# A change to a kernel

A Trainium2 kernel in raw Bass. Each change is traced through the code before it is run; then its result is given, and at the end why.

## The inputs

The reference program's inputs, by name, type and shape:

~~~text
x: float32 [2, 512, 128]
cond_256: float32 [2, 32]
L0_cond_rms_w: float32 [128]
L0_cond_wg_W: float32 [128, 8]
L0_cond_wg_b: float32 [8]
L0_cond_gg_W: float32 [32, 8]
L0_cond_gg_b: float32 [8]
L0_cond_W1: float32 [8, 128, 256]
L0_cond_b1: float32 [8, 256]
L0_cond_W2: float32 [8, 256, 256]
L0_cond_b2: float32 [8, 256]
L0_cond_W3: float32 [8, 256, 128]
L0_cond_b3: float32 [8, 128]
L0_ffn_q_w: float32 [128, 128]
L0_ffn_q_b: float32 [128]
L0_ffn_k_w: float32 [128, 64]
L0_ffn_k_b: float32 [64]
L0_ffn_v_w: float32 [128, 64]
L0_ffn_v_b: float32 [64]
L0_ffn_o_w: float32 [128, 128]
L0_ffn_o_b: float32 [128]
L0_ffn_router_w: float32 [128, 8]
L0_ffn_router_b: float32 [8]
L0_ffn_w1: float32 [8, 128, 256]
L0_ffn_b1: float32 [8, 256]
L0_ffn_w2: float32 [8, 256, 128]
L0_ffn_b2: float32 [8, 128]
L1_cond_Wqkv: float32 [384, 128]
L1_cond_bqkv: float32 [384]
L1_cond_Wout: float32 [128, 128]
L1_cond_bout: float32 [128]
L1_cond_Wc1: float32 [128, 160]
L1_cond_bc1: float32 [128]
L1_cond_Wc2: float32 [16, 128]
L1_cond_bc2: float32 [16]
L1_cond_We1: float32 [128, 32]
L1_cond_be1: float32 [128]
L1_cond_We2: float32 [128, 128]
L1_cond_be2: float32 [128]
L1_cond_ln_g: float32 [128]
L1_cond_ln_b: float32 [128]
L1_ffn_router_w: float32 [16, 128]
L1_ffn_router_b: float32 [16]
L1_ffn_w1: float32 [16, 128, 512]
L1_ffn_b1: float32 [16, 512]
L1_ffn_w2: float32 [16, 512, 128]
L1_ffn_b2: float32 [16, 128]
~~~

## The kernel

This version passes the check below. Parts that the changes do not touch are left out, as marked.

~~~python
import concourse.bass as bass
from concourse import mybir
from contextlib import ExitStack
P = 128
B, S, D = 2, 512, 128
TPB = S // P
NT = B * TPB
EA, MA = 8, 256
EB, MB = 8, 256
EC, MC = 16, 512
CAP = 160
WA = 4 * MA + 4
GA = ((1, 4), (4, 8))
NTA = tuple(2 * (b - a) + EA - 1 for a, b in GA)
# ... lines 15 to 17 left out
RING, YRING = 6, 4
# ... lines 19 to 22 left out
H = 16
HPG = 4
NG = H // HPG
SL = 32
VW = 16
HD = (4, 8)
# ... lines 29 to 31 left out
ON_CHIP = tuple((L, G) for L in range(2) for G in (0, 1, 2, 4))
NSEL = 3
WB = 4 * MB // 2 + 2
# ... lines 35 to 42 stand in the diff
LATE = [("wqk0", P), ("bqk0", 1), ("wv0", H * HD[0]), ("bv0", H * HD[0]), ("wo0", P), ("bo0", 1),
        ("rb_w", EB), ("rb_b", EB), ("b2b", P),
        ("wq1", P), ("wk1", P), ("wv1", P), ("bq1", 1), ("bk1", 1), ("bv1", P),
# ... lines 46 to 49 left out
def places(fields):
    at, out = 0, {}
# ... lines 52 to 57 left out
def build(nc, x_tok_d, xT_d, early_d, late_d, sel_d, wa_d, wb_d, wc_d, out_d):
# ... lines 59 to 61 left out
    with ctx:
# ... lines 63 to 84 left out
        sel0 = sb("sel0", [P, NSEL, 4, P], F32R)
# ... lines 86 to 88 left out
        wb = f32_at["wb"][:, :].rearrange("p (e n) -> p e n", e=EB)
        wc_late = f32_at["wc_late"][:, :].rearrange("p (e n) -> p e n", e=EC // 2)
        wc = [wa[:, e, 0:2 * MC] if e < EC // 2 else wc_late[:, e - EC // 2, :] for e in range(EC)]
        ident_r = sb("ident_r", [P, P], F32R)
# ... lines 93 to 106 left out
        work = f32_at["work"]
# ... lines 108 to 111 left out
        OT, aoT, tT = work[:, 3072:3584], work[:, 3584:4096], work[:, 4096:4608]
        h1_a = work[:, 1024:1792].rearrange("p (i c s) -> p i c s", i=3, c=2)
        y_a = work[:, 1792:2304].rearrange("p (i d) -> p i d", i=YRING)
# ... lines 115 to 121 left out
        wb_ring = wa_space[:, 0:RINGB * WB].rearrange("p (r n) -> p r n", r=RINGB)
# ... lines 123 to 127 left out
        xTb = work[:, 0:1024].rearrange("p (i s) -> p i s", i=8)
# ... lines 129 to 133 left out
        kL = sb("kL", [P, S], F32R)
        NV = B * TPB * H * VW
        v_c = sb("v_c", [P, NV + S])
        vaug = v_c[:, 0:NV].rearrange("p (b t h v) -> p b t h v", b=B, t=TPB, h=H)
        cT = v_c[:, NV:NV + S]
        Kp = sb("Kp", [P, 3, HPG, S], F32R)
        Ks = sb("Ks", [P, 2, S])
        over = cT[:, 0:32].rearrange("p (e t) -> p e t", e=EA)
        tiles_of, first_at = cT[:, 32:40], cT[:, 40:48]
        below = cT[:, 64:128].rearrange("p (e f) -> p e f", e=EA)
        rank = cT[:, 128:160].rearrange("p (t e) -> p t e", t=TPB)
        picked = cT[:, 160:224].rearrange("p (k t e) -> p k t e", k=2, t=TPB)
        ends, expert_f = cT[0:1, 224:232], cT[0:1, 232:248]
        past = cT[0:1, 256:384].rearrange("p (i e) -> p i e", e=EA)
        Qs = sb("Qs", [P, 3, S], F32R)
# ... lines 149 to 155 stand in the diff
            return xp1[q][:, 0:n, :] if g == 1 else (xp0 if g == 0 else xp_b[g - 2])[:, 4 * q:4 * q + n, :]
        rden = sb("rden", [P, TPB, HPG])
# ... lines 158 to 167 left out
        coh = sb("coh", [P, TPB, H])
        coh2 = sb("coh2", [P, B, TPB, H])
        vsum = sb("vsum", [B, B, P])
# ... lines 171 to 194 left out
        taken = {s: sem("taken_" + s) for s in SLOTS}
        def ps(s):
            a, b = SLOTS[s]
            return PS[:, a, :] if b == a + 1 else PS[:, a:b, :]
# ... lines 199 to 208 left out
        dve_chain = sem("dve_chain")
        oha_ready, put_a_ready, ring_set = sem("oha_ready"), sem("put_a_ready"), sem("ring_set")
        x_put, y_got = ([sem(f"{n}{g}") for g in range(4)] for n in ("x_rows_put", "y_rows_got"))
        xp_in = [[sem(f"xp_in{g}_{q}") for q in range(TPB)] for g in range(4)]
        y_out = [sem(f"y_rows_out{r}") for r in range(YRING)]
        c0_ready, keys_clear, keys_set = sem("c0_ready"), sem("keys_clear"), sem("keys_set")
        x_clear = [sem(f"x_rows_clear{g}") for g in range(2)]
        c1_ready = sem("c1_ready")
# ... lines 217 to 236 left out
        filled_at = {}
        def wait_full(eng, key):
            s, n = filled_at[key]
            eng.wait_ge(full[s], n)
            return ps(s)
        def wait_taken(eng, key):
            s, n = filled_at[key]
            eng.wait_ge(taken[s], n)
        NGB = B * NG
        STEPS = NGB * TPB
        def maxima_at(i, place):
            n = 3 if i in (TPB - 1, TPB) else 2
            first = 2 * (i + TPB + 1) + (0 if i < TPB else 1 if i == TPB else 2)
# ... lines 250 to 291 stand in the diff
                  (S1 + 5, 1): [("xp", 1, 2)], (S1 + 9, 1): [("xp", 1, 3)],
                  (12, 2): [("weightsT_a", 0)], (13, 2): [("bias_a", 0)], (14, 2): [("weightsT_a", 1)],
# ... lines 294 to 314 left out
        def xp_at(g, i):
            return 4 * ((TPB * g + i // 4) % 2) + i % 4
# ... lines 317 to 335 left out
        def _(pe):
            fills = {s: 0 for s in SLOTS}
            mm = nc.tensor.matmul
            def claim(key, s):
                if fills[s]:
                    pe.wait_ge(taken[s], fills[s])
                fills[s] += 1
                filled_at[key] = (s, fills[s])
                return ps(s)
            def filled(last, key):
                last.then_inc(full[filled_at[key][0]], 1)
            in_turn = {"on": False, "n": 0}
            def spot(usual):
                if not in_turn["on"]:
                    return usual
                in_turn["n"] += 1
                return ("m0", "m1", "mi")[in_turn["n"] % 3]
            def transposes(key, s, tiles, n=P, k=P):
                p = claim(key, s)
                for i, t in enumerate(tiles):
                    last = nc.tensor.transpose(p[0:n, i * P:i * P + k] if k == P else p[0:n, i * k:(i + 1) * k],
                                               t, ident[0:k, 0:k])
                filled(last, key)
            def warm(n, s):
                for _ in range(n):
                    mm(ps(s), ident_r[:, :], Kp[:, 0, 0, :], start=True, stop=True)
            def keep_warm(n):
                pe.wait_ge(taken["m0"], fills["m0"])
                for _ in range(n):
                    mm(ps("m0"), Qs[:, 0, 0:P], Kp[:, 0, 0, :], start=True, stop=True)
# ... lines 366 to 383 left out
            def attention(L):
# ... lines 385 to 389 left out
                def qk(b, i):
# ... lines 391 to 400 left out
                def tanh(b):
# ... lines 402 to 414 left out
                def stack(G, i):
# ... lines 416 to 419 left out
                    w, at, key = (2, 0)[i], G % NG, (L, "stack", G, i)
# ... lines 421 to 441 left out
                def place_maxima(G):
                    pe.wait_ge(MP_ready, L * NGB + G + 1)
# ... lines 444 to 449 left out
                def scores(i, jp):
                    G, kt = divmod(i, TPB)
# ... lines 452 to 459 left out
                def values(i):
                    G, kt = divmod(i, TPB)
                    b, g = divmod(G, NG)
                    if kt == 0:
                        claim((L, "pv", G), "pv")
                        wait_taken(pe, (L, "v", b))
                    p = ps("pv")
                    for jp in range(2):
# ... lines 468 to 474 stand in the diff
                    else:
                        filled(last, (L, "pv", G))
                def turn(G):
                    wait_taken(pe, (L, "pv", G))
                    transposes((L, "o", G), spot("mi"), [OT[:, q * P:(q + 1) * P] for q in range(TPB)])
                def aoT_(b):
# ... lines 481 to 485 left out
                    wait_taken(pe, (L, "o", (b + 1) * NG - 1))
# ... lines 487 to 490 left out
                def proj(b):
                    wait_taken(pe, (L, "aoT", b))
# ... lines 493 to 501 left out
                def mrow(b):
                    wait_taken(pe, ("mla", b))
                    transposes(("mrow", b), spot("m0"), [mlaT[:, (b * TPB + t) * P:(b * TPB + t + 1) * P] for t in range(TPB)])
                def logits(b):
# ... lines 506 to 514 left out
                def count(b):
# ... lines 516 to 523 left out
                    filled(last, ("count", b))
                def job(name, *at):
                    if name in ("stackK", "stackQ"):
# ... lines 527 to 533 stand in the diff
                         "maxT": place_maxima, "aoT": aoT_, "proj": proj}[name](*at)
# ... lines 535 to 540 stand in the diff
                            maxima(*m)
                        for k in jobs(L, i, 0):
                            job(*k)
                        if i:
                            values(i - 1)
                        for m in maxima_at(i, 1):
# ... lines 547 to 554 stand in the diff
                        keep_warm(4)
                        aoT_(B - 1)
                        keep_warm(3)
                        proj(B - 1)
# ... lines 559 to 567 left out
                mm(ps("p5")[:, 0:P], ident, ident, start=True, stop=True)
            pe.wait_ge(xT_in, 16)
            def a_h1(n):
# ... lines 571 to 574 left out
                else:
                    pe.wait_ge(ring_set, n - S0 + 1)
                    wait_taken(pe, ("xp", g, i // 4))
# ... lines 578 to 597 left out
            def count_a(g):
                pe.wait_ge(consts_b, 2)
                pe.wait_ge(oha_ready, g + 1)
                p = claim(("acount", g), spot("mi"))[:, 0:(TPB + 1) * EA].rearrange("p (t e) -> p t e", e=EA)
                mm(p, before_b[:, :], oha[:, g % 2, :, :], start=True, stop=False)
                for u in range(1, TPB + 1):
                    last = mm(p[:, u:, :], ones_b[:, :], oha[:, g % 2, 0:TPB + 1 - u, :], start=False, stop=(u == TPB))
# ... lines 605 to 612 stand in the diff
            def bias(kind, b, rows):
                wait_taken(pe, (kind, "cwT", b))
                p = claim((kind, "bias", b), "pv" if kind == "a" else spot("mi"))
# ... lines 616 to 623 left out
            first = attention(0)
# ... lines 625 to 634 left out
            for n in range(NIA + 2):
# ... lines 636 to 644 left out
                    a_h1(n + 2)
                for k in a_jobs.get((n, 2), []):
# ... lines 647 to 689 stand in the diff
            keep_warm(60)
            def turned(kind, q, src, n):
                tiles = 4 if kind == "pk" else 2
                transposes((kind, q), ("pv", "mi")[n % 2], [src[tiles * q + i] for i in range(tiles)])
# ... lines 694 to 727 left out
        def _(act):
            A = nc.scalar.activation
# ... lines 730 to 746 left out
            A(rstd[:, :], ssq[:, :], ACT.Sqrt).then_inc(sd_done, 1)
            def a_h1(n):
# ... lines 749 to 753 left out
                last.then_inc(taken[filled_at["a1", n][0]], 1)
            def a_h2(n):
# ... lines 756 to 761 left out
                last.then_inc(taken[filled_at["a2", n][0]], 1)
            def a_out(n):
                p = wait_full(act, ("a3", n))[:, 0:P]
                if n < EA:
                    A(y_dense[:, n, :], p, ACT.Copy).then_inc(taken["m0"], 1)
                else:
                    s = n - S0
                    if s >= YRING:
                        act.wait_ge(y_out[s % YRING], 16 * (s // YRING))
                    A(y_a[:, s % YRING, :], p, ACT.Copy).then_inc(taken["m0"], 1)
            def gates_a():
                act.wait_ge(shifted, 1)
                A(pr[:, :, 0:EA], lg[:, :, 0:EA], ACT.Exp).then_inc(expd, 1)
            def xp(g, q):
                p = wait_full(act, ("xp", g, q))
# ... lines 777 to 782 stand in the diff
                    A(cT, p, ACT.Copy).then_inc(taken[filled_at[(L, "cT", b)][0]], 1)
                def qk(b, i):
                    p = wait_full(act, (L, "qk", b, i))
# ... lines 786 to 788 left out
                    A(hi[:, :], p, ACT.Identity, bias=la("bqk0" if L == 0 else ("bq1", "bk1")[i])).then_inc(H_done, 1)
                def tanh(b):
                    p = wait_full(act, ("tanh", b))
                    A(tT, p, ACT.Tanh, bias=bc1c[:, b:b + 1]).then_inc(taken[filled_at[("tanh", b)][0]], 1)
                def coh_(b):
                    wait_taken(act, ("coh", b))
                    A(coh[:, :, :], coh2[:, b, :, :], ACT.Exp, scale=-1.0).then_inc(coh_e, 1)
                def stackK(G, half):
# ... lines 797 to 799 left out
                    if (L, G) in PLACED:
                        n = PLACED.index((L, G))
                        act.wait_ge(Kp_set, HPG * (n - 1))
                        A(Ks[:, n % 2, :], p, ACT.Identity, bias=la("minus")).then_inc(taken[filled_at[(L, "stack", G, 0)][0]], 1)
# ... lines 804 to 807 left out
                    if half:
                        last.then_inc(taken[filled_at[(L, "stack", G, 0)][0]], 1)
                def stackQ(G):
                    p = wait_full(act, (L, "stack", G, 1))
                    A(Qs[:, G % 3, :], p, ACT.Copy).then_inc(taken[filled_at[(L, "stack", G, 1)][0]], 1)
                def shifted_queries(G):
                    p = wait_full(act, (L, "mT", G))
                    A(Qm[:, G % 2, :], p, ACT.Copy).then_inc(taken[filled_at[(L, "mT", G)][0]], 1)
                def exps(i, jp):
                    G, kt = divmod(i, TPB)
# ... lines 818 to 825 stand in the diff
                def aoT_(b):
                    p = wait_full(act, (L, "aoT", b))
                    A(aoT, p, ACT.Copy).then_inc(taken[filled_at[(L, "aoT", b)][0]], 1)
                def proj(b):
                    if L == 0:
                        p = wait_full(act, ("mla", b))
                        A(mlaT[:, b * S:(b + 1) * S], p, ACT.Identity, bias=la("bo0")).then_inc(taken[filled_at[("mla", b)][0]], 1)
                    else:
                        p = wait_full(act, ("yT", b))
                        A(yT[:, b * S:(b + 1) * S], p, ACT.Identity, bias=la("bout_col")).then_inc(taken[filled_at[("yT", b)][0]], 1)
                def gates_b(b):
                    act.wait_ge(shifted, 1 + b + 1)
                    T = slice(b * TPB, (b + 1) * TPB)
                    A(pr[:, T, 0:EB], lg[:, T, 0:EB], ACT.Exp).then_inc(expd, 1)
                def mrow(b):
                    p = wait_full(act, ("mrow", b))
                    if b:
                        act.wait_ge(x_put[2], 16 * 2 * TPB)
                    A(mla_rows.rearrange("p t d -> p (t d)"), p, ACT.Copy).then_inc(taken[filled_at["mrow", b][0]], 1)
                def count(b):
                    act.wait_ge(gdiff, b + 1)
                    T = slice(b * TPB, (b + 1) * TPB)
                    A(gate[:, 1, T], gden[:, T], ACT.Exp).then_inc(gexp, 1)
                def job(name, *at):
                    if name in ("stackK", "stackK2"):
                        stackK(at[0], int(name == "stackK2"))
                    elif name in ("cT", "qk", "tanh", "coh", "stackQ", "maxT", "aoT", "proj", "mrow", "gates_b", "count", "xp"):
                        {"mrow": mrow, "gates_b": gates_b, "xp": xp, "count": count, "cT": cT_, "qk": qk, "tanh": tanh, "coh": coh_,
# ... lines 854 to 859 stand in the diff
                            job(*k)
                        if i and i % TPB == 0:
# ... lines 862 to 869 left out
            first = attention(0)
# ... lines 871 to 879 left out
            for n in range(NIA + 2):
# ... lines 881 to 890 left out
                        act.wait_ge(wa_in[n + 2], 16)
                    a_h1(n + 2)
# ... lines 893 to 915 stand in the diff
                p = wait_full(act, ("c1", e))
                if e >= 2:
                    wait_full(act, ("c2", e - 2))
                for c in range(FC):
                    o = LATE_AT["b1c"][0] + FC * e + c
                    last = A(hC[:, e % 2, c, :], p[:, c // 2, (c % 2) * CAP:(c % 2 + 1) * CAP], ACT.Gelu,
                             bias=late[:, o:o + 1])
                last.then_inc(taken[f"s{e % 2}"], 1)
            for kind, k in c_steps:
                if kind == "h1":
                    c_h1(k)
                elif kind != "out" and k % 2:
# ... lines 928 to 933 left out
                    A(to, p, ACT.Copy).then_inc(taken[filled_at[(kind, k)][0]], 1)
        @block.vector
        def _(dve):
# ... lines 937 to 958 left out
            V.tensor_copy(ident_r[:, :], ident).then_inc(consts_r, 1)
            V.tensor_copy(before_b[:, :], ea("before")).then_inc(consts_b, 1)
# ... lines 961 to 965 left out
            pv = p[:, 0:B * EA].rearrange("p (b e) -> p b e", b=B)
            V.tensor_tensor(gbias[:, :, :], pv, ea("gg_b").unsqueeze(1).to_broadcast([P, B, EA]),
                            ALU.add).then_inc(taken["mi"], 1)
            dve.wait_ge(taken["mi"], 1)
# ... lines 970 to 975 left out
            pv = p[:, 0:NT * EA].rearrange("p (t e) -> p t e", e=EA)
            V.tensor_tensor(lg[:, :, 0:EA], pv, wide(rstd[:, :], EA), ALU.mult).then_inc(taken["m0"], 1)
            dve.wait_ge(taken["m0"], 1)
# ... lines 979 to 982 left out
            def experts_a(g):
                T = range(g * TPB, (g + 1) * TPB)
                top2(EA, lg, T)
                a = GA[g][0]
                V.tensor_tensor(oha[:, g, a - g * TPB:TPB, :], oh[:, 0, a:T[-1] + 1, 0:EA], oh[:, 1, a:T[-1] + 1, 0:EA],
                                ALU.add).then_inc(oha_ready, 1)
            def places_a(g):
                T = slice(g % 2 * TPB, (g % 2 + 1) * TPB)
                p = wait_full(dve, ("acount", g))[:, 0:(TPB + 1) * EA].rearrange("p (t e) -> p t e", e=EA)
                link(V.tensor_tensor(over[:, :, :], wide(p[:, TPB, :], TPB),
                                     ea("steps").unsqueeze(1).to_broadcast([P, EA, TPB]), ALU.is_gt))
                link(V.reduce_sum(tiles_of[:, :], over[:, :, :], AX.X))
                link(V.tensor_tensor(below[:, :, :], tiles_of[:, :].unsqueeze(1).to_broadcast([P, EA, EA]),
                                     ea("lower").rearrange("p (e f) -> p e f", e=EA), ALU.mult))
                link(V.reduce_sum(first_at[:, :], below[:, :, :], AX.X))
                V.tensor_tensor(rank[:, :, :], p[:, 0:TPB, :], first_at[:, :].unsqueeze(1).to_broadcast([P, TPB, EA]),
                                ALU.add).then_inc(taken[filled_at["acount", g][0]], 1)
# ... lines 1000 to 1016 left out
            def ring(s, e):
                if s >= RING:
                    wait_full(dve, ("a3", S0 + s - RING))
                V.tensor_copy(wa_ring[:, s % RING, :], wa[:, bass.ds(e, 1), :].rearrange("p a n -> p (a n)")
                              ).then_inc(ring_set, 1)
            def expert_b(m):
                b, i = divmod(m, NTB)
                return dve.value_load(expert_of[0:1, b, i:i + 1], min_val=0, max_val=EB - 1)
            def ring_b(m, e):
                if m >= RINGB:
# ... lines 1027 to 1032 stand in the diff
                link(V.reduce_sum(rsm[:, T], pr[:, T, 0:EB], AX.X))
                link(V.reciprocal(rsm[:, T], rsm[:, T]))
                link(V.tensor_tensor(pr[:, T, 0:2], pr[:, T, 0:2], wide(rsm[:, T], 2), ALU.mult))
# ... lines 1036 to 1044 left out
            def sum_b(b, part):
# ... lines 1046 to 1056 left out
                else:
                    last.then_inc(c1_ready, 1)
# ... lines 1059 to 1071 left out
            def sum_a(g, part):
# ... lines 1073 to 1108 left out
            def weightsT(kind, b):
                p = wait_full(dve, (kind, "cwT", b))
                V.tensor_copy(cwT[:, :], p[0:EA, :]).then_inc(taken[filled_at[(kind, "cwT", b)][0]], 1)
            def bias(kind, b, acc):
# ... lines 1113 to 1115 left out
                    V.tensor_copy(a, p).then_inc(taken[filled_at[(kind, "bias", b)][0]], 1)
                else:
                    dve.wait_ge(x_cond_set, 1)
                    V.tensor_tensor(a, a, p, ALU.add).then_inc(taken[filled_at[(kind, "bias", b)][0]], 1)
# ... lines 1120 to 1130 left out
                    V.tensor_copy(fpT[:, :], p[:, 0:B]).then_inc(taken["mi"], 1)
# ... lines 1132 to 1144 left out
            def attention(L):
                hd = HD[L]
                def qk(b, i):
# ... lines 1148 to 1150 left out
                    bias = la("bqk0" if L == 0 else ("bq1", "bk1")[i])
# ... lines 1152 to 1183 left out
                def place(G):
# ... lines 1185 to 1211 left out
                def logits(b):
# ... lines 1213 to 1258 left out
                def job(name, *at):
# ... lines 1260 to 1263 left out
                    elif name in ("logits", "count", "weightsT", "bias", "qk", "v", "coh", "vsum", "turn", "y", "sum_a", "sum_b",
                                  "count_a", "gates_b", "ring"):
                        {"sum_b": sum_b, "count_a": places_a, "gates_b": gates_b, "ring": lambda m: ring_b(m, expert_b(m)), "y": y_, "logits": logits, "count": count, "weightsT": lambda b: weightsT("b", b),
                         "bias": lambda b: bias("b", b, x1), "qk": qk, "v": v, "coh": coh_, "vsum": vsum_,
                         "sum_a": sum_a, "turn": norm}[name](*at)
# ... lines 1269 to 1274 stand in the diff
                            maxima(*m)
                        for k in jobs(L, i, 0):
                            job(*k)
# ... lines 1278 to 1286 left out
            first = attention(0)
# ... lines 1288 to 1294 left out
            following = expert(RING)
            for n in range(EA, NIA + 2):
# ... lines 1297 to 1303 left out
                if RING <= s < sum(NTA) - 1:
                    following = expert(s + 1)
                for k in a_jobs.get((n, 1), []) + a_jobs.get((n, 2), []):
                    a_job(*k)
# ... lines 1308 to 1332 stand in the diff
            for kind, k in c_steps:
                if kind == "out":
# ... lines 1335 to 1341 left out
                if kind in ("pk", "eo") and k % 2 == 0:
# ... lines 1343 to 1348 left out
                    V.tensor_copy(to, p).then_inc(taken[filled_at[(kind, k)][0]], 1)
# ... lines 1350 to 1359 left out
        def _(sp):
# ... lines 1361 to 1373 left out
            def rows_in(g):
                sp.wait_ge(x_put[g], 16 * 2 * (GA[g][1] - GA[g][0] if g < 2 else TPB))
                for q in range(TPB):
                    n = min(4 * q + 4, NTG[g])
                    sp.dma_start(xp_tok(g, q), x_put_d[g].rearrange("(t p) d -> p t d", p=P)[:, 4 * q:n, :]
                                 ).then_inc(xp_in[g][q], 16)
# ... lines 1380 to 1388 left out
            def parts(L, b):
                first = HPG * min(G % NG for l, G in LOADED if (l, G // NG) == (L, b))
# ... lines 1391 to 1403 left out
            def stacks(L, G):
# ... lines 1405 to 1414 left out
                elif L:
                    wait_taken(sp, (0, "mT", NGB - 3 + (G - NGB) % 3))
# ... lines 1417 to 1421 left out
            def results(g):
                for i in range(NTA[g]):
                    n = (S0, S1)[g] + i
                    wait_taken(sp, ("a3", n))
                    sp.dma_start(y_put_d[g][i * P:(i + 1) * P, :], y_a[:, (n - S0) % YRING, :]
                                 ).then_inc(y_out[(n - S0) % YRING], 16)
# ... lines 1428 to 1443 left out
            def results_b(b):
                for i in range(NTB):
                    m = b * NTB + i
# ... lines 1447 to 1457 stand in the diff
            sp.wait_ge(c1_ready, B)
            for q in (0, 1):
# ... lines 1460 to 1466 stand in the diff
                sp.dma_start(pk_tok[:, 4 * q:4 * q + 4, :],
                             packed_d.rearrange("(t p) c -> p t c", p=P)[:, 4 * q:4 * q + 4, :]).then_inc(pk_in[q], 16)
# ... lines 1469 to 1478 left out
        def _(pool):
            blank = ao[:, :, :].rearrange("p t d -> p (t d)")
            nc.gpsimd.memset(blank[:, 0:D], 0.0).then_inc(zero_ready, 1)
            nc.gpsimd.memset(blank[:, D:ROW], float(2 * NPAIR)).then_inc(zero_ready, 1)
# ... lines 1483 to 1487 left out
            nc.gpsimd.memset(vaug[:, :, :, :, :], 0.0).then_inc(pool_clear, 1)
            pool.wait_ge(pool_clear, 1)
            nc.gpsimd.memset(vaug[:, :, :, :, HD[0]:HD[0] + 1], 1.0).then_inc(clear0, 1)
# ... lines 1491 to 1505 left out
            def place_keys(L, groups):
                for G in groups:
                    n = PLACED.index((L, G))
                    if (L, G) in LOADED:
                        loads = sum(1 for at in LOADED[:LOADED.index((L, G)) + 1] if PLACED.index(at) % 2 == n % 2)
                        pool.wait_ge(keys_in[n % 2], STACK_IN * loads)
                    else:
                        wait_taken(pool, (L, "stack", G, 0))
                    if G >= 3:
                        wait_full(pool, (L, "s", TPB * (G - 3) + TPB - 1, 1))
                    elif L:
                        wait_full(pool, (0, "s", TPB * (NGB - 3 + (G - NGB) % 3) + TPB - 1, 1))
                    for j in range(HPG):
                        rows = slice(SL * j, SL * (j + 1))
                        nc.gpsimd.tensor_copy(Kp[rows, G % 3, j, :], Ks[rows, n % 2, :]).then_inc(Kp_set, 1)
                        pool.wait_ge(Kp_set, HPG * n + j + 1)
# ... lines 1522 to 1534 left out
            pool.wait_ge(keys_set, 2 + HPG)
# ... lines 1536 to 1542 left out
            def rows_out(b):
                pool.wait_ge(put_a_ready, 2 + b + 1)
                wait_taken(pool, ("mrow", b))
# ... lines 1546 to 1554 left out
            def results_back(b):
                for r in range(YRING):
                    pool.wait_ge(y_out[r], 16 * len(range(r, sum(NTG[:2 + b + 1]), YRING)))
                for t in range(b * TPB, (b + 1) * TPB):
                    rows_back(2 + b, t)
            rows_out(0)
# ... lines 1561 to 1574 stand in the diff
                nc.gpsimd.tensor_copy(to_pack[:, 1, T, 0:D], y[:, T, :]).then_inc(pack_ready, 1)
                pool.wait_ge(put_ready, b + 1)
# ... lines 1577 to 1646 left out
    for at, (L, G) in enumerate((L, G) for L in range(2) for G in range(NSEL)):
# ... lines 1648 to 1678 left out
~~~

## The check

Each version is built for the chip and then run in the instruction-level simulator with its race detector on. The run must end, and the outputs must be finite and agree with the reference within bounds. A version can fail by a data race, a semaphore race, a deadlock, NaN or inf, wrong values, a read of memory that it has not written, or a refusal by the build. The simulator fills memory that was never written with NaN and refuses most reads of bytes that still belong to an earlier tile.

## Change 1, to the kernel above

~~~diff
--- before.py
+++ after.py
@@ -35,8 +35,8 @@
 NTB = 2 * TPB + EB - 1
 NTG = NTA + (NTB, NTB)
 RINGB = 6
-GAP_B = 8
-LOOPS_B = 2 * NTB + GAP_B + 2
+BURST = (28, 4)
+MOVED = 20
 EARLY = [("wg", EA), ("rms", 1), ("gg", EA), ("cond_rep", B * P), ("wg_b", EA), ("gg_b", EA),
          ("b3a", P), ("cond", B), ("iota", EC), ("ident", P),
          ("steps", TPB), ("lower", EA * EA), ("tile_at", EC), ("before", P)]
@@ -149,7 +149,9 @@
         Qm = sb("Qm", [P, 2, S], F32R)
         mx = sb("mx", [P, 2, TPB, HPG])
         MP = sb("MP", [P, TPB, HPG, SL], F32R)
-        E4 = wc_late[:, 0:4, :].rearrange("p a (b c) -> p a b c", b=2)
+        E4 = [t[:, 0:4 * 2 * S].rearrange("p (a b c) -> p a b c", a=4, b=2) for t in (f32_at["wc_late"], f32_at["wb"])]
+        def exps_at(L, i):
+            return E4[L == 1 and i >= MOVED]
         xp1 = [t.bitcast(F32).rearrange("p (t d) -> p t d", d=D) for t in (kH[:, :], kL[:, :], Qm[:, 0, :], Qm[:, 1, :])]
         def xp_tok(g, q):
             n = min(4 * q + 4, NTG[g]) - 4 * q
@@ -250,42 +252,37 @@
             return [divmod(h, 2) for h in (range(first, first + 1) if place == 0 else range(first + 1, first + n))]
         PARTS_OUT, STACK_IN = 16 * 6, 16 * HPG
         LOADED = [(L, G) for L in range(2) for G in range(NGB) if (L, G) not in ON_CHIP]
-        PLACED = sorted(LOADED + [(0, 4), (1, 1), (1, 2), (1, 4)])
+        PLACED = sorted(LOADED + [(0, 4), (1, 2), (1, 4)])
         def queries_at(L, G):
             return STACK_IN * sum(1 for at in LOADED[:LOADED.index((L, G)) + 1] if at[1] % 3 == G % 3)
         def jobs(L, i, place):
             G, kt = divmod(i, TPB)
             if place == 0:
+                turn_at = 1 if (L, G) == (0, NG) else 2
                 return ({1: [("stackQ", 2)], 4: [("sum_a", 1, 0)], 8: [("stackQ", 4)]},
-                        {4: [("sum_b", 1, 0)], 9: [("stackQ", 4)]})[L].get(i, []) + {2: [("turn", G - 1)] * (G > 0),
-                                                                  3: [("maxT", G + 1)] * (G + 1 < NGB)}.get(kt, [])
+                        {6: [("sum_b", 1, 0)], 7: [("cT", 1)], 9: [("stackQ", 4)]})[L].get(i, []) \
+                    + [("turn", G - 1)] * (G > 0 and kt == turn_at) + [("maxT", G + 1)] * (kt == 3 and G + 1 < NGB)
             out = ({4: [("sum_a", 1, 1)], 5: [("cT", 1)], 6: [("qk", 1, 0)], 7: [("stackK", 4)], 9: [("v", 1)]},
-                   {1: [("vsum", 0)], 4: [("sum_b", 1, 1)], 5: [("cT", 1)], 6: [("qk", 1, 0)], 7: [("qk", 1, 1)],
-                    8: [("stackK", 4)], 10: [("tanh", 1)], 11: [("coh", 1)], 13: [("v", 1)], 14: [("vsum", 1)]})[L].get(i, [])
+                   {0: [("gates_b", 1)], 1: [("vsum", 0), ("ring", NTB), ("ring", NTB + 1)],
+                    2: [("weightsT", 1), ("ring", NTB + 2), ("ring", NTB + 3)],
+                    3: [("bias", 1), ("ring", NTB + 4), ("ring", NTB + 5)],
+                    6: [("sum_b", 1, 1)], 7: [("qk", 1, 0)], 8: [("qk", 1, 1)], 9: [("stackK", 4)],
+                    11: [("tanh", 1)], 12: [("coh", 1)], 14: [("v", 1)], 15: [("vsum", 1)]})[L].get(i, [])
             mid = NG * TPB
-            out += ({mid + 3: [("aoT", 0)], mid + 4: [("proj", 0)], mid + 5: [("mrow", 0), ("logits", 0)],
-                     mid + 7: [("count_a", 2)], mid + 9: [("gates_b", 0)], mid + 12: [("weightsT", 0), ("ring", 0), ("ring", 1)],
-                     mid + 13: [("bias", 0), ("ring", 2), ("ring", 3)], mid + 14: [("ring", 4), ("ring", 5)]},
+            out += ({mid + 2: [("aoT", 0)], mid + 3: [("proj", 0)], mid + 4: [("mrow", 0), ("logits", 0)],
+                     mid + 5: [("count_a", 2)], mid + 7: [("gates_b", 0)], mid + 8: [("ring", 0), ("ring", 1)],
+                     mid + 9: [("ring", 2), ("ring", 3)], mid + 10: [("ring", 4), ("ring", 5)],
+                     mid + 13: [("weightsT", 0)], mid + 14: [("bias", 0)]},
                     {mid + 5: [("aoT", 0)], mid + 6: [("proj", 0)], mid + 9: [("y", 0)],
                      STEPS - 6: [("logits", 0)], STEPS - 4: [("count", 0)]})[L].get(i, [])
             return out
-        LATE_B = {(1, 0): [("turn", NGB - 1)], (2, 1): [("aoT", B - 1)], (4, 0): [("proj", B - 1)],
-                  (5, 0): [("mrow", B - 1), ("logits", B - 1)], (8, 0): [("count_a", 3)], (11, 0): [("gates_b", B - 1)],
-                  (12, 0): [("weightsT", B - 1)], (13, 0): [("bias", B - 1)]}
-        XP_B = {(2, 1): [("xp", 2, 1)], (6, 1): [("xp", 2, 2)], (10, 1): [("xp", 2, 3)], (22, 2): [("xp", 3, 0)],
-                (24, 1): [("xp", 3, 1)], (28, 1): [("xp", 3, 2)], (32, 1): [("xp", 3, 3)]}
-        NEXT_B = {(16, 2): [("sum_b", 0, None), ("cT", 0)], (17, 2): [("qk", 0, 0)], (18, 0): [("qk", 0, 1)],
-                  (19, 0): [("stackK", 0), ("stackK2", 0)], (19, 2): [("stackQ", 0), ("stackK", 1)],
-                  (20, 0): [("stackQ", 1), ("v", 0)], (20, 2): [("max", 0, 0), ("max", 0, 1)],
-                  (21, 0): [("stackK", 2)], (21, 2): [("max", 1, 0), ("max", 1, 1)],
-                  (22, 0): [("stackQ", 2)], (24, 2): [("max", 2, 0), ("max", 2, 1)],
-                  (26, 0): [("max", 3, 0), ("max", 3, 1)], (28, 2): [("place", 0), ("max", TPB, 0)],
-                  (30, 2): [("maxT", 0), ("max", TPB, 1)], (38, 0): [("tanh", 0)], (38, 2): [("coh", 0)]}
-        def fill_jobs(n, place):
-            at = (n, place)
-            return [(0, k) for k in LATE_B.get(at, [])] + [(0, k) for k in XP_B.get(at, [])] + [(1, k) for k in NEXT_B.get(at, [])]
-        def item_b(n):
-            return n if 0 <= n < NTB else n - GAP_B if NTB + GAP_B <= n < 2 * NTB + GAP_B else None
+        FILL = [(0, "turn", NGB - 1), (0, "aoT", 1), (0, "proj", 1), (0, "mrow", 1), (0, "logits", 1), (0, "warm", 12),
+                (1, "sum_b", 0, None), (1, "cT", 0), (0, "warm", 4), (1, "qk", 0, 0), (0, "count_a", 3), (1, "qk", 0, 1),
+                (0, "warm", 6), (1, "stackK", 0), (1, "stackK2", 0), (1, "stackQ", 0), (1, "v", 0), (1, "max", 0, 0), (1, "max", 0, 1),
+                (1, "stackK", 1), (1, "stackK2", 1), (1, "max", 1, 0), (1, "max", 1, 1), (1, "stackQ", 1), (1, "tanh", 0),
+                (1, "max", 2, 0), (1, "max", 2, 1), (1, "stackK", 2), (1, "max", 3, 0), (1, "max", 3, 1), (1, "stackQ", 2),
+                (1, "place", 0), (1, "max", TPB, 0), (1, "coh", 0), (1, "maxT", 0), (1, "max", TPB, 1)]
+        XP_AT = {5: 2, 9: 3}
         a_jobs = {(1, 0): [("count_a", 0)], (3, 2): [("count_a", 1)], (5, 2): [("gates_a",)],
                   (S0 - 2, 1): [("xp", 0, 0)], (S0 + 1, 1): [("xp", 0, 1)], (S0 + 5, 1): [("xp", 0, 2)],
                   (S0 + 9, 1): [("xp", 0, 3)], (S1 - 3, 0): [("xp", 1, 0)], (S1 + 1, 1): [("xp", 1, 1)],
@@ -468,7 +465,7 @@
                         wait_taken(pe, (L, "s", i, jp))
                     for j in range(HPG):
                         r = 2 * (i % 2) + j // 2
-                        last = mm(p[SL * j:SL * j + VW, :], vaug[:, b, kt, g * HPG + j, :], E4[:, r, j % 2, :],
+                        last = mm(p[SL * j:SL * j + VW, :], vaug[:, b, kt, g * HPG + j, :], exps_at(L, i)[:, r, j % 2, :],
                                   start=(kt == 0), stop=(kt == TPB - 1), tile_position=(0, SL * j))
                     if kt < TPB - 1:
                         last.then_inc(pv_read, 1)
@@ -527,7 +524,7 @@
                         stack(at[0], ("stackK", "stackQ").index(name))
                     elif name == "max":
                         maxima(*at)
-                    elif name not in ("stackK2", "place", "sum_a", "sum_b", "gates_b", "ring"):
+                    elif name not in ("stackK2", "place", "sum_a", "sum_b", "gates_b", "ring", "warm"):
                         {"y": y_, "logits": logits, "count": count, "weightsT": lambda b: weightsT("b", b),
                          "bias": lambda b: bias("b", b, la("b2b")), "cT": cT_, "qk": qk, "v": v, "tanh": tanh,
                          "coh": coh_, "vsum": vsum_, "turn": turn, "mrow": mrow, "count_a": count_a, "xp": xp,
@@ -535,6 +532,10 @@
                 def main():
                     in_turn["on"] = True
                     for i in range(STEPS):
+                        if i == BURST[L]:
+                            for jp in range(2):
+                                wait_taken(pe, (L, "s", i - 1, jp))
+                            sorted_b(L)
                         scores(i, 0)
                         scores(i, 1)
                         for m in maxima_at(i, 0):
@@ -547,8 +548,8 @@
                             maxima(*m)
                         for k in jobs(L, i, 1):
                             job(*k)
-                    in_turn["on"] = False
                     if L == 1:
+                        in_turn["on"] = False
                         values(STEPS - 1)
                         keep_warm(3)
                         turn(NGB - 1)
@@ -605,8 +606,39 @@
                 filled(last, ("acount", g))
             def xp(g, q):
                 pe.wait_ge(xp_in[g][q], 16)
-                transposes(("xp", g, q), "mi" if g < 2 else ("m0", "m1")[q % 2],
+                transposes(("xp", g, q), spot("mi"),
                            [xp_tok(g, q)[:, t, :] for t in range(min(4 * q + 4, NTG[g]) - 4 * q)])
+            def b_h1(m):
+                g, i = 2 + m // NTB, m % NTB
+                pe.wait_ge(ring_set, sum(NTA) + m + 1)
+                wait_taken(pe, ("xp", g, i // 4))
+                p, w = claim(("b1", m), ("p2", "p3")[m % 2]), wb_ring[:, m % RINGB, :]
+                for c in range(2):
+                    last = mm(p[:, c * P:(c + 1) * P], w[:, c * P:(c + 1) * P], xTb[:, xp_at(g, i), :], start=True, stop=True)
+                filled(last, ("b1", m))
+            def b_out(m):
+                wait_taken(pe, ("b1", m))
+                p, w = claim(("b2", m), ("p4", "p5")[m % 2]), wb_ring[:, m % RINGB, :]
+                for k in range(2):
+                    o = MB + k * P
+                    last = mm(p[:, 0:P], h1_a[:, m % 3, k, :], w[:, o:o + P], start=(k == 0), stop=(k == 1))
+                filled(last, ("b2", m))
+            def sorted_b(b):
+                for q in (0, 1):
+                    xp(2 + b, q)
+                for n in range(NTB + 2):
+                    if n >= 2:
+                        b_out(b * NTB + n - 2)
+                    if n in XP_AT:
+                        xp(2 + b, XP_AT[n])
+                    if n < NTB:
+                        b_h1(b * NTB + n)
+                for n in (NTB - 2, NTB - 1):
+                    wait_taken(pe, ("b2", b * NTB + n))
+            def fill_warm(n):
+                wait_taken(pe, (0, "pv", NGB - 1))
+                for _ in range(n):
+                    mm(ps("pv"), ident_r[:, :], sel0[:, 0, :, :].rearrange("p w s -> p (w s)"), start=True, stop=True)
             def weightsT(kind, b):
                 pe.wait_ge(cw_ready, (b + 1) if kind == "a" else B + b + 1)
                 transposes((kind, "cwT", b), spot("mi"), [cw[:, b * TPB + t, :] for t in range(TPB)], n=EA)
@@ -647,43 +679,13 @@
                     a_job(*k)
                     warm(WARM_A.get((n, k[0]), 0), "p3")
             first["main"]()
-            def b_h1(m):
-                g, i = 2 + m // NTB, m % NTB
-                pe.wait_ge(ring_set, sum(NTA) + m + 1)
-                wait_taken(pe, ("xp", g, i // 4))
-                p, w = claim(("b1", m), ("p2", "p3")[m % 2]), wb_ring[:, m % RINGB, :]
-                for c in range(2):
-                    last = mm(p[:, c * P:(c + 1) * P], w[:, c * P:(c + 1) * P], xTb[:, xp_at(g, i), :], start=True, stop=True)
-                filled(last, ("b1", m))
-            def b_out(m):
-                wait_taken(pe, ("b1", m))
-                p, w = claim(("b2", m), ("p4", "p5")[m % 2]), wb_ring[:, m % RINGB, :]
-                for k in range(2):
-                    o = MB + k * P
-                    last = mm(p[:, 0:P], h1_a[:, m % 3, k, :], w[:, o:o + P], start=(k == 0), stop=(k == 1))
-                filled(last, ("b2", m))
             second = attention(1)
-            def fill_job(L, name, *at):
-                if name == "max":
-                    at = (*at, ("m1", "pv"))
-                (first, second)[L]["job"](name, *at)
             first["values"](STEPS - 1)
-            xp(2, 0)
-            for n in range(LOOPS_B):
-                for L, k in fill_jobs(n, 0):
-                    fill_job(L, *k)
-                if item_b(n - 2) is not None:
-                    b_out(item_b(n - 2))
-                for L, k in fill_jobs(n, 1):
-                    fill_job(L, *k)
-                if n == NTB + 1:
-                    keep_warm(20)
-                if item_b(n) is not None:
-                    b_h1(item_b(n))
-                for L, k in fill_jobs(n, 2):
-                    fill_job(L, *k)
-            for m in (2 * NTB - 2, 2 * NTB - 1):
-                wait_taken(pe, ("b2", m))
+            for L, name, *at in FILL:
+                if name == "warm":
+                    fill_warm(*at)
+                else:
+                    (first, second)[L]["job"](name, *at)
             second["main"]()
             second["job"]("logits", 1)
             second["job"]("count", 1)
@@ -777,6 +779,20 @@
                 n, a = min(4 * q + 4, NTG[g]) - 4 * q, xp_at(g, 4 * q)
                 to = (xpT if g < 2 else xTb)[:, a:a + n, :].rearrange("p i s -> p (i s)")
                 A(to, p[:, 0:n * P], ACT.Copy).then_inc(taken[filled_at["xp", g, q][0]], 1)
+            def b_h1(m):
+                p, w = wait_full(act, ("b1", m)), wb_ring[:, m % RINGB, :]
+                if m >= 3:
+                    wait_full(act, ("b2", m - 3))
+                for c in range(2):
+                    last = A(h1_a[:, m % 3, c, :], p[:, c * P:(c + 1) * P], ACT.Gelu, bias=w[:, 2 * MB + c:2 * MB + c + 1])
+                last.then_inc(taken[filled_at["b1", m][0]], 1)
+            def sorted_b(b):
+                for q in (0, 1):
+                    xp(2 + b, q)
+                for n in range(NTB):
+                    if n in XP_AT:
+                        xp(2 + b, XP_AT[n])
+                    b_h1(b * NTB + n)
             def attention(L):
                 def cT_(b):
                     p = wait_full(act, (L, "cT", b))
@@ -818,8 +834,10 @@
                     if jp == 0 and kt != 1 and i:
                         Gu, ku = divmod(i - 2, TPB)
                         act.wait_ge(pv_read, (L * NGB + Gu) * (TPB - 1) + ku + 1)
+                    if (L, i, jp) == (1, MOVED, 0):
+                        act.wait_ge(c1_ready, B)
                     p = wait_full(act, (L, "s", i, jp))
-                    A(E4[:, 2 * (i % 2) + jp, :, :], p, ACT.Exp, scale=float(HD[L]) ** -0.5).then_inc(taken[f"s{jp}"], 1)
+                    A(exps_at(L, i)[:, 2 * (i % 2) + jp, :, :], p, ACT.Exp, scale=float(HD[L]) ** -0.5).then_inc(taken[f"s{jp}"], 1)
                 def take_values(G):
                     p = wait_full(act, (L, "pv", G))
                     A(OT, p, ACT.Copy).then_inc(taken["pv"], 1)
@@ -854,6 +872,8 @@
                          "stackQ": stackQ, "maxT": shifted_queries, "aoT": aoT_, "proj": proj}[name](*at)
                 def main():
                     for i in range(STEPS):
+                        if i == BURST[L]:
+                            sorted_b(L)
                         exps(i, 0)
                         exps(i, 1)
                         for k in jobs(L, i, 0):
@@ -893,23 +913,10 @@
                 for k in a_jobs.get((n, 2), []):
                     a_job(*k)
             first["main"]()
-            def b_h1(m):
-                p, w = wait_full(act, ("b1", m)), wb_ring[:, m % RINGB, :]
-                if m >= 3:
-                    wait_full(act, ("b2", m - 3))
-                for c in range(2):
-                    last = A(h1_a[:, m % 3, c, :], p[:, c * P:(c + 1) * P], ACT.Gelu, bias=w[:, 2 * MB + c:2 * MB + c + 1])
-                last.then_inc(taken[filled_at["b1", m][0]], 1)
             second = attention(1)
             first["take_values"](NGB - 1)
-            xp(2, 0)
-            for n in range(LOOPS_B):
-                for L, k in fill_jobs(n, 0) + fill_jobs(n, 1):
-                    (first, second)[L]["job"](*k)
-                if item_b(n) is not None:
-                    b_h1(item_b(n))
-                for L, k in fill_jobs(n, 2):
-                    (first, second)[L]["job"](*k)
+            for L, *job in FILL:
+                (first, second)[L]["job"](*job)
             second["main"]()
             second["job"]("count", 1)
             def c_h1(e):
@@ -1027,6 +1034,16 @@
                     wait_full(dve, ("b2", m - RINGB))
                 V.tensor_copy(wb_ring[:, m % RINGB, :], wb[:, bass.ds(e, 1), :].rearrange("p a n -> p (a n)")
                               ).then_inc(ring_set, 1)
+            def sorted_b(b):
+                for n in range(NTB):
+                    m, more = b * NTB + n, n + RINGB < NTB
+                    if more:
+                        following = expert_b(m + RINGB)
+                    p, s = wait_full(dve, ("b2", m)), sum(NTA) + m
+                    dve.wait_ge(y_out[s % YRING], 16 * (s // YRING))
+                    V.tensor_copy(y_a[:, s % YRING, :], p[:, 0:P]).then_inc(taken[filled_at["b2", m][0]], 1)
+                    if more:
+                        ring_b(m + RINGB, following)
             def gates_b(b):
                 T = slice(b * TPB, (b + 1) * TPB)
                 dve.wait_ge(expd, 1 + b + 1)
@@ -1269,6 +1286,8 @@
                 def main():
                     for i in range(STEPS):
                         G, kt = divmod(i, TPB)
+                        if i == BURST[L]:
+                            sorted_b(L)
                         if kt == TPB - 2 and 0 < G < NGB - 1:
                             place(G + 1)
                         for m in maxima_at(i, 0):
@@ -1308,25 +1327,10 @@
             dve.wait_ge(wb_in, 16 * EB)
             first["main"]()
             second = attention(1)
-            for n in range(LOOPS_B):
-                for L, k in fill_jobs(n, 0):
-                    (first, second)[L]["job"](*k)
-                m = item_b(n - 2)
-                if m is not None:
-                    more = m + RINGB < NTB * (m // NTB + 1)
-                    if more:
-                        following = expert_b(m + RINGB)
-                    p, s = wait_full(dve, ("b2", m)), sum(NTA) + m
-                    dve.wait_ge(y_out[s % YRING], 16 * (s // YRING))
-                    V.tensor_copy(y_a[:, s % YRING, :], p[:, 0:P]).then_inc(taken[filled_at["b2", m][0]], 1)
-                    if more:
-                        ring_b(m + RINGB, following)
-                if n == NTB + 1:
-                    for m in range(NTB, NTB + RINGB):
-                        ring_b(m, expert_b(m))
+            for L, *job in FILL:
+                (first, second)[L]["job"](*job)
+                if job[0] == "turn":
                     V.memset(vaug[:, :, :, :, HD[1]:HD[1] + 1], 1.0)
-                for L, k in fill_jobs(n, 1) + fill_jobs(n, 2):
-                    (first, second)[L]["job"](*k)
             second["main"]()
             second["job"]("logits", 1)
             second["job"]("count", 1)
@@ -1447,11 +1451,12 @@
                     s = sum(NTA) + m
                     wait_taken(sp, ("b2", m))
                     sp.dma_start(y_put_d[2 + b][i * P:(i + 1) * P, :], y_a[:, s % YRING, :]).then_inc(y_out[s % YRING], 16)
-            for b in range(B):
-                rows_in(2 + b)
-                results_b(b)
+            rows_in(2)
+            results_b(0)
             parts(1, 0)
             stacks(1, 3)
+            rows_in(3)
+            results_b(1)
             parts(1, 1)
             for G in range(5, NGB):
                 stacks(1, G)
@@ -1460,7 +1465,7 @@
                 sp.dma_start(wa[:, 4 * q:4 * q + 4, 0:2 * MC], wc_d[:, 4 * q:4 * q + 4, :]).then_inc(wc_in[q], 16)
             wait_taken(sp, (1, "stack", 4, 1))
             sp.dma_start(wc_late[:, 4:8, :], wc_d[:, 12:16, :]).then_inc(wc_in[3], 16)
-            wait_taken(sp, (1, "pv", B * NG - 1))
+            wait_taken(sp, (1, "pv", (MOVED - 1) // TPB))
             sp.dma_start(wc_late[:, 0:4, :], wc_d[:, 8:12, :]).then_inc(wc_in[2], 16)
             sp.wait_ge(putted, 16 * 2 * NT)
             for q in range(NQ):
@@ -1561,14 +1566,14 @@
             results_back(0)
             rows_out(1)
             pool.wait_ge(x_put[3], 16 * 2 * TPB)
-            place_keys(1, [1, 2])
+            place_keys(1, [2, 3])
             results_back(1)
             pool.wait_ge(zeroed, ZEROED)
             pool.wait_ge(y_got[3], 16 * 2 * TPB)
             nc.gpsimd.tensor_copy(to_pack[:, :, :, D], la("pair").rearrange("p (k t) -> p k t", k=2)
                                   ).then_inc(pack_ready, 1)
             pool.wait_ge(pack_ready, 1)
-            place_keys(1, range(3, NGB))
+            place_keys(1, range(4, NGB))
             for b in range(B):
                 T = slice(b * TPB, (b + 1) * TPB)
                 wait_taken(pool, ("y", b))
~~~

### Trace

1. Hunks in order.
- Constants: `GAP_B`/`LOOPS_B` go; `BURST=(28,4)` and `MOVED=20` come.
- `E4` becomes two views, over `wc_late` and `wb`.
- Schedule: `PLACED` loses (1,1); `jobs` is retimed; `FILL` and `XP_AT` replace `LATE_B`/`XP_B`/`NEXT_B`.
- PE: `values` uses `exps_at`; `main` calls `sorted_b`; `in_turn` stays on between layers; `xp` rotates m0/m1/mi; `fill_warm` is new on bank pv.
- ACT: `b_h1` moves, `sorted_b` is new, and a `c1_ready` wait appears at (1,20,0).
- DVE: `sorted_b` is new; the `vaug` memset now follows job "turn".
- SP: `parts(1,0)` and `stacks(1,3)` precede `rows_in(3)`; the last wc load waits on pv group 4.
- Pool: `place_keys(1,[2,3])`, then `range(4,NGB)`.

2. Sizes. NTB = 2·4+8−1 = 15, NGB = 8, STEPS = 32. The `wb` view takes 4·2·512 = 4096 columns; `wb` holds 8·WB = 8·514 = 4112. It fits. Each `[:, r, j % 2, :]` is 512 columns, one bank of moving data.

3. Does Exp overwrite `wb` while ring copies still read it? Its readers are the DVE `ring_b` copies; the last are inside `sorted_b(1)` at L=1 step 4. ACT at step 20 does `act.wait_ge(c1_ready, B)`. The second increment comes from `sum_b(1, ...)` at step 6, later on the same DVE queue. Each ring copy was also consumed by `b_h1` behind `ring_set`, and its result went through `y_out` to batch 1's gather. Closed.

4. Is `wc_late[:, 0:4]` loaded too early? Steps 0..19 use that view and `values(19)` ends group 4. SP waits `(1, "pv", (MOVED - 1) // TPB)` = group 4, whose fill covers those matmuls. Closed.

5. PSUM in the burst. `b_h1` and `b_out` use p2..p5. If these alias s0/s1 (the table is left out), PE first runs `wait_taken(pe, (L, "s", i - 1, jp))` for both halves, i.e. step 27 or step 3. At the end, `b_out` has waited every b1 taken, and the closing loop waits b2 of m=13 and 14 (28 and 29 in the second burst). `scores` then meets free banks.

6. Trips of `sorted_b(0)`. xp quarters 0 and 1 fill xTb slots 0–3 and 4–7. At n=5, quarter 2 rewrites 0–3; ACT has already done `b_h1(4)`, whose full wait means PE finished items 0–3. At n=9, quarter 3 rewrites 4–7 after item 8. Item 8 waits for quarter 2, issued at n=5. On DVE, m=0 waits b2 and refills ring slot 0 with item 6; m=8 refills item 14; m=9..14 refill none. Batch 1's items 15..20 come as "ring" jobs at steps 1–3, before the burst at 4. Counts agree.

7. Key placement. PLACED is (0,3)…(0,7) at 0–4, then (1,2)=5, (1,3)=6, (1,4)=7. ACT for (1,2) waits Kp_set ≥ 16. (1,1) is now written directly and has its `stackK2` in FILL. Pool's (1,2) waits L=0 step 4·5+3 = 23, the last user of slot 2. Pool's (1,3) waits L=1 step 3, before the burst. Group 4 follows `results_back(1)`, fed by that burst, and its first maxima come at step 10. No cycle appears in the printed waits.

8. Is `rows_in(3)` blocked by SP's earlier `stacks(1,3)`? Its keys and queries need batch-0 projections, and slot reuse needs group 0's mT; all are FILL jobs. The remaining lines of `stacks` are left out. No cycle shows.

9. `fill_warm` writes pv after `wait_taken(pe, (0, "pv", NGB - 1))`, and the next pv claim is PE's own `values`. It reads `ident_r` and `sel0`, both F32R. Any later reload of `sel0` is in left-out lines.

10. The `vaug` memset follows DVE's turn of group 7. PE's turn waited for pv taken, so `values(31)` has finished reading `vaug`. Closed.

11. Does reordering FILL break an alias? The scratch of `places_a` lives inside `cT`:
`over = cT[:, 0:32]...`, `tiles_of, first_at = cT[:, 32:40], cT[:, 40:48]`, `below = cT[:, 64:128]`, `rank = cT[:, 128:160]`.
ACT's `cT_` writes the whole buffer: `A(cT, p, ACT.Copy)`. The old schedule had `(8, 0): [("count_a", 3)]` and `(16, 2): [("sum_b", 0, None), ("cT", 0)]`, so the scratch was dead before cT was filled. The new order is:
`(1, "cT", 0), (0, "warm", 4), (1, "qk", 0, 0), (0, "count_a", 3), (1, "qk", 0, 1)`, with `(1, "v", 0)` further on.
DVE therefore writes `over` and the rest onto layer 1's filled cT.

12. Who still reads cT then? The PE bodies of `qk` and `v` are left out. Their operand is inferred: every schedule puts `cT` before `qk` and `v` of the same batch. On that reading, rows 0–159 of the free axis are replaced before `qk(0,1)` or `v(0)` finishes with them.

13. Is there any order between them? `places_a(3)` starts with `wait_full(dve, ("acount", g))`. PE fills acount after `qk(0,0)`, and the Trainium skill's TensorE page says matmuls complete in program order, so `qk(0,0)` is safe. `qk(0,1)` comes next on PE. Its claim rotates among three banks, so it waits on an older fill, not acount's taken. Nothing printed makes PE wait for the DVE scratch, or DVE wait for `qk(0,1)`. The skill's overview says unsynchronised access by two engines to one memory is a real hazard, which is this case: DVE write against PE read of cT.

14. Is layer 0 hit likewise? There cT(1) is at step 5, v(1) at step 9 and count_a(2) at step 21, so those are apart. In layer 1 the main loop has no count_a and cT(1) is at step 7. Only the FILL placement clashes.

15. Weighing. The burst, ring, E4 move and key slots close on printed lines. The clash on cT in FILL is the first fault met and exists on every schedule: `qk(0,1)` and the `places_a(3)` writes are unordered, and wrong values would follow in layer 1's keys or values. With the race detector on, a data race is the expected first report. The remaining doubt is the unseen operand of `qk`.

Verdict before the run: it fails with a data race (chance of passing: 12 in 100).

### Result

The version failed with a data race.

~~~text
RaceCondition: Single-core race (core 0)
WRITE(v_c) without proper synchronization with prior op READ(v_c) which is PE instruction #1021, but this WRITE is only synchronized with PE instructions through #1020.
Prior Instruction I-1833 :  PE Matmult wait:S[taken_m1]>=59 out=[dt.float32@PS_set+512:[[4096, 128], [1, 512]]] in=[dt.float32@v_c_set+2048:[[2560, 128], [1, 512]], dt.float32@late_set+658:[[3000, 128], [1, 128]]] start_tensor_calc=True stop_tensor_calc=True tile_size=(128, 128) tile_position=(0, 0)  update:S[full_m1]++1
Current Instruction I-5951 : DVE TensorTensor wait:S[full_m0]>=86 out=[dt.float32@v_c_set+2048:[[2560, 128], [1, 32]]] in=[dt.float32@PS_set+32:[[4096, 128], [1, 8], [0, 4]], dt.float32@early_set+563:[[775, 128], [0, 8], [1, 4]]] op=AluOpType.is_gt  update:S[dve_chain]++1
~~~

## Trying a fix

Steps 11 to 13 found it: DVE I-5951 is the `is_gt` write of `over` over cT's first 32 columns, synchronized through PE #1020, while PE #1021 (I-1833) reads cT. `count_a` 3 must precede `sum_b`, so that cT is filled after its scratch is dead.

~~~diff
--- before.py
+++ after.py
@@ -278,5 +278,5 @@
             return out
         FILL = [(0, "turn", NGB - 1), (0, "aoT", 1), (0, "proj", 1), (0, "mrow", 1), (0, "logits", 1), (0, "warm", 12),
-                (1, "sum_b", 0, None), (1, "cT", 0), (0, "warm", 4), (1, "qk", 0, 0), (0, "count_a", 3), (1, "qk", 0, 1),
+                (0, "count_a", 3), (1, "sum_b", 0, None), (1, "cT", 0), (0, "warm", 4), (1, "qk", 0, 0), (1, "qk", 0, 1),
                 (0, "warm", 6), (1, "stackK", 0), (1, "stackK2", 0), (1, "stackQ", 0), (1, "v", 0), (1, "max", 0, 0), (1, "max", 0, 1),
                 (1, "stackK", 1), (1, "stackK2", 1), (1, "max", 1, 0), (1, "max", 1, 1), (1, "stackQ", 1), (1, "tanh", 0),
~~~

`places_a(3)` now precedes `sum_b` on DVE, as before the change. The cT product likely waits for that sum, which would order ACT's cT write after the scratch. `logits` 1 still precedes `count_a`, so `oha_ready` can be met. PE's bank rotation shifts, but consumers follow `filled_at`. The main risk is a second fault hidden in left-out lines, such as a reload of `sel0`, the bursts' banks or the new key slots. Chance of passing: 66 in 100.

The patched version passed the check.

The pass confirms that with `count_a` 3 ahead of `sum_b` no unordered access to cT is left; it was not run on a chip. The patch cures the fault and gives up only the place of `count_a` between the two `qk` jobs. "`count_a` 3 must precede `sum_b`" is too strong: a place after the last job that reads this cT, before the next fill, would also keep the two apart. Which job reads it last is in left-out lines (the PE bodies of `v` and of `tanh`, which follows `v` in `FILL`), and no such place was run. The forecast's ordering through the sum rests on left-out lines.

## Why change 1 failed

The deciding rule, from the message and the skill's overview, is that two engines touching the same bytes, at least one of them writing, need a semaphore between them. Before change 1 the alias was the same, but the scratch job stood ahead of `sum_b` and `cT` in the schedule, so its values were dead when cT was filled. A chip could be harmed: cT, which this matmul reads, is overwritten while it may be reading.

The trace in hindsight. The verdict before the run was right, with the right cause. Steps 11 to 13 decided it.

Step 12 is false in one count: "rows 0–159 of the free axis are replaced". The printed scratch views are columns 0:48 and 64:224, and on partition 0 also 224:248 and 256:384, so 48 to 63 are not named and the scratch reaches past 159.

Step 6 is false in one detail: quarter 3 holds only three tiles (items 12 to 14 of 15), so it rewrites slots 4 to 6 of xTb, not 4 to 7. Its conclusion is not affected.

Step 12 inferred the operand of `qk`, whose body is left out; the message shows a PE matmul reading all of cT, which settles that PE still reads it at that point. That the matmul belongs to `qk(0,1)` is almost certain from the order in `FILL`. The reading by `v(0)` stays unsettled. Steps 8 and 9 rested partly on left-out lines (`stacks`, reloads of `sel0`); the patched version keeps that code and passed. No second fault showed.

To carry over. When a schedule is reordered, list each scratch view that shares bytes with a live buffer, and check that the scratch job still falls outside the span from the buffer's fill to its last read, and that waits, or one engine's own order where that suffices, keep it there. A wait on the PE matmul just before a reader does not cover that reader.
